# A change to a kernel

A Trainium2 kernel in raw Bass. Each change is traced through the code before it is run; then its result is given, and at the end why.

## The inputs

From the reference program:

~~~python
kernel_name = 'mk_xattn_ffn_d4_seqx_r8_9af2fc'
~~~

The reference program's inputs, by name, type and shape:

~~~text
x: float32 [16, 256, 128]
ctx_512: float32 [16, 1601, 64]
L0_xattn_Wk: float32 [128, 128]
L0_xattn_bk: float32 [128]
L0_xattn_Wq: float32 [128, 128]
L0_xattn_bq: float32 [128]
L0_xattn_Wv: float32 [128, 128]
L0_xattn_bv: float32 [128]
L0_xattn_Wck: float32 [64, 128]
L0_xattn_bck: float32 [128]
L0_xattn_Wcq: float32 [128, 128]
L0_xattn_bcq: float32 [128]
L0_xattn_Wcv: float32 [64, 128]
L0_xattn_bcv: float32 [128]
L0_xattn_Wp: float32 [128, 128]
L0_xattn_bp: float32 [128]
L0_ffn_hasher_w: float32 [32, 128]
L0_ffn_keys: float32 [32, 32]
L0_ffn_values_down: float32 [32, 128, 32]
L0_ffn_values_up: float32 [32, 32, 128]
L0_ffn_scale: float32 [1]
L1_xattn_Wq: float32 [128, 128]
L1_xattn_Wkv: float32 [256, 64]
L1_xattn_Wo: float32 [128, 128]
L1_ffn_w1: float32 [512, 128]
L1_ffn_conv_w: float32 [512, 1, 3]
L1_ffn_conv_b: float32 [512]
L1_ffn_w2: float32 [128, 512]
L2_xattn_ln1_g: float32 [128]
L2_xattn_ln1_b: float32 [128]
L2_xattn_ln2_g: float32 [128]
L2_xattn_ln2_b: float32 [128]
L2_xattn_a1_wq: float32 [16, 128, 32]
L2_xattn_a1_wk: float32 [16, 128, 32]
L2_xattn_a1_wv: float32 [16, 128, 32]
L2_xattn_a1_li1_w: float32 [512, 128]
L2_xattn_a1_li1_b: float32 [128]
L2_xattn_a1_lnx_g: float32 [128]
L2_xattn_a1_lnx_b: float32 [128]
L2_xattn_a1_lny_g: float32 [128]
L2_xattn_a1_lny_b: float32 [128]
L2_xattn_a1_ln3_g: float32 [128]
L2_xattn_a1_ln3_b: float32 [128]
L2_xattn_a1_li2_w: float32 [128, 512]
L2_xattn_a1_li2_b: float32 [512]
L2_xattn_a1_li3_w: float32 [512, 128]
L2_xattn_a1_li3_b: float32 [128]
L2_xattn_a2_wq: float32 [16, 128, 32]
L2_xattn_a2_wk: float32 [16, 64, 32]
L2_xattn_a2_wv: float32 [16, 64, 32]
L2_xattn_a2_li1_w: float32 [512, 128]
L2_xattn_a2_li1_b: float32 [128]
L2_xattn_a2_lnx_g: float32 [128]
L2_xattn_a2_lnx_b: float32 [128]
L2_xattn_a2_lny_g: float32 [64]
L2_xattn_a2_lny_b: float32 [64]
L2_xattn_a2_ln3_g: float32 [128]
L2_xattn_a2_ln3_b: float32 [128]
L2_xattn_a2_li2_w: float32 [128, 512]
L2_xattn_a2_li2_b: float32 [512]
L2_xattn_a2_li3_w: float32 [512, 128]
L2_xattn_a2_li3_b: float32 [128]
L2_ffn_Wg: float32 [8, 128]
L2_ffn_ln_scale: float32 [8, 128]
L2_ffn_ln_bias: float32 [8, 128]
L2_ffn_W1: float32 [8, 128, 32]
L2_ffn_b1: float32 [8, 32]
L2_ffn_W2: float32 [8, 32, 128]
L2_ffn_b2: float32 [8, 128]
L3_xattn_Wq: float32 [128, 128]
L3_xattn_bq: float32 [128]
L3_xattn_Wk: float32 [64, 128]
L3_xattn_bk: float32 [128]
L3_xattn_Wv: float32 [64, 128]
L3_xattn_bv: float32 [128]
L3_xattn_Wo: float32 [128, 128]
L3_xattn_bo: float32 [128]
L3_ffn_Wg: float32 [16, 128]
L3_ffn_We_gate: float32 [16, 64, 128]
L3_ffn_We_up: float32 [16, 64, 128]
L3_ffn_We_down: float32 [16, 128, 64]
L3_ffn_Ws_gate: float32 [256, 128]
L3_ffn_Ws_up: float32 [256, 128]
L3_ffn_Ws_down: float32 [128, 256]
L3_ffn_Wsg: float32 [1, 128]
~~~

## The kernel

This version passes the check below. Parts that the changes do not touch are left out, as marked.

~~~python
from contextlib import ExitStack
import concourse.bass as bass
from concourse import mybir
F32 = mybir.dt.float32
BF16 = mybir.dt.bfloat16
U32 = mybir.dt.uint32
ALU = mybir.AluOpType
ACT = mybir.ActivationFunctionType
AX = mybir.AxisListType
P = 128
BATCH, TOK, C, CC, NKEY = 16, 256, 128, 64, 1601
HEADS = 16
QUADS = HEADS // 4
QT = TOK // P
FTOK = 512
FT = FTOK // P
FSTEPS = BATCH * TOK // FTOK
# ... lines 18 to 29 left out
class Sems:
    def __init__(self, nc, ctx, stage, names):
        self.work = {n: ctx.enter_context(nc.semaphore(f"{stage}_{n}")) for n in names + ["iter_done"]}
        self.go = {e: ctx.enter_context(nc.semaphore(f"{stage}_go_{e}")) for e in ("pe", "act", "dve", "pool")}
    def __getitem__(self, name):
        return self.work[name]
    def end_iteration(self, eng, who):
        eng.drain().then_inc(self["iter_done"], 1)
        eng.wait_ge(self.go[who], 1)
        eng.sem_clear(self.go[who])
    def next_iteration(self, sp):
        sp.wait_ge(self["iter_done"], 4)
        nums = sorted(s.num for s in self.work.values())
        if nums[-1] - nums[0] + 1 == len(nums):
            sp.sem_clear(range(nums[0], nums[-1] + 1))
        else:
            for s in self.work.values():
                sp.sem_clear(s)
        for s in self.go.values():
            sp.sem_inc(s, 1)
class Chain:
    def __init__(self, eng, sem):
        self.eng, self.sem, self.n = eng, sem, 0
    def __call__(self, ins):
        ins.then_inc(self.sem, 1)
        self.n += 1
        self.eng.wait_ge(self.sem, self.n)
class Mem:
    def __init__(self, nc, ctx, stage):
        self.nc, self.ctx, self.stage = nc, ctx, stage
    def __call__(self, name, shape, dt=F32):
        return self.ctx.enter_context(self.nc.sbuf_tensor(f"{self.stage}_{name}", shape, dt))
def load_weights(nc, ctx, stage, pairs, prepare=None):
# ... lines 63 to 76 left out
def ln_stats(dve, S, L, tiles, rows=None):
    for t, x in enumerate(tiles):
        ins = dve.bn_stats(L.st[0:x.shape[0], t, :], x)
    L.chain(ins)
    for t, x in enumerate(tiles):
        ins = dve.bn_aggr(L.mv[0:x.shape[0], t, :], L.st[0:x.shape[0], t, :])
    ins.then_inc(S["ln_var"], 1)
    L.count += 1
    dve.wait_ge(S["ln_rstd"], L.count)
def ln_apply(dve, L, t, out, x):
    n = x.shape[0]
    return dve.tensor_scalar(out, x, L.mv[0:n, t, 0:1], L.rs[0:n, t, 0:1], ALU.subtract, ALU.mult)
def ln_rstd(pool, S, L, k, nt):
    pool.wait_ge(S["ln_var"], k + 1)
    pool.tensor_scalar(L.ve[:, 0:nt, :], L.mv[:, 0:nt, 1:2], EPS, None, ALU.add).then_inc(S["ln_eps"], 1)
    pool.wait_ge(S["ln_eps"], k + 1)
    pool.tensor_tensor(L.rs[:, 0:nt, :], L.ve[:, 0:nt, :], L.mh[:, 0:nt, :], ALU.pow).then_inc(S["ln_rstd"], 1)
LN_SEMS = ["ln_var", "ln_eps", "ln_rstd"]
# ... lines 95 to 97 left out
        self.st = sb("ln_st", [P, n, 6])
        self.mv = sb("ln_mv", [P, n, 2])
# ... lines 100 to 105 left out
    def begin(self, chain):
        self.chain, self.count = chain, 0
# ... lines 108 to 110 left out
        self.tiles, self.chunks = key_tiles(nk), key_chunks(nk)
# ... lines 112 to 119 left out
        self.S4, self.bank, self.ident = G.S4, G.bank, G.ident
# ... lines 121 to 136 left out
    steps = [(s, g, t) for s in sources for g in range(QUADS) for t in range(s.T)]
    end = len(steps)
    at, units_at = {}, {}
# ... lines 140 to 191 left out
    plan = []
    for n in range(max([end - 1] * with_core + [LAG8 - 1] + list(at) + list(units_at)) + 1):
        units = units_at.get(n, [])
# ... lines 195 to 253 left out
        j, rest = k // 2 % 2, k // 4
        return rest % QT, j, k % 2, rest // QT
def attention8(nc, G, stage, x_in, x_out, w, with_self):
# ... lines 257 to 267 left out
    with ExitStack() as ctx:
        sb = Mem(nc, ctx, stage)
# ... lines 270 to 273 left out
        x_res, res = sb("x_res", [P, QT, C]), sb("res", [P, QT, C])
# ... lines 275 to 286 left out
        L = LnMem(sb, QT)
# ... lines 288 to 291 left out
        W_sb = {n: sb(n, list(w[n].shape)) for n in names_w + names_b}
        by_dim = sb("by_dim", [P, P])
        turned = {n: sb(f"{n}_by_dim", list(w[n].shape)) for n in names_w if n[0:2] in ("wq", "wk")}
# ... lines 295 to 299 left out
        S = Sems(nc, ctx, stage, ["x_in", "ctx_in", "ahead_in", "x_res_in", "ln_done", "side_ps", "side_done", "part0", "left",
                                  "part1", "part2", "parts_out", "stacked_first", "stacked_rest", "max_in0", "max_in1", "max_scores0", "max_scores1",
                                  "max_taken", "max_rows", "scores0", "scores1", "probs", "masked", "pv", "heads_out",
                                  "x_out", "dve_own"] + LN_SEMS)
# ... lines 304 to 312 left out
        load_weights(nc, ctx, stage, [(W_sb[n][...], w[n]) for n in names_w + names_b], prepare)
        s_bias = ctx.enter_context(nc.semaphore(f"{stage}_bias"))
# ... lines 315 to 546 left out
        def seg_dve(dve, plan, n_turns, p, prev, cur, nxt, ahead):
            chain = Chain(dve, S["dve_own"])
            for e in plan:
                if e.kind == "unit":
                    qt, j, a, c = e.s.unit8(e.k)
                    bank = max_bank[e.u % 3]
# ... lines 553 to 645 left out
        with nc.Block() as block:
            @block.sync
            def _(sp):
                batches(sp, seg_sync)
            @block.tensor
            def _(pe):
                batches(pe, seg_pe)
            @block.scalar
            def _(act):
                batches(act, seg_act)
            @block.vector
            def _(dve):
                batches(dve, seg_dve)
            @block.gpsimd
            def _(pool):
# ... lines 661 to 679 left out
def schedule32(s, with_tail, with_core, with_next, with_ahead):
    steps = [(g, j) for g in range(QUADS) for j in range(len(s.pairs))]
    n_steps, per_quad = len(steps), len(s.pairs)
    at, units_at = {}, {}
    def put(i, slot, kind, **k):
        at.setdefault((i, slot), []).append(Ev(kind, **k))
    def prepare(i, slot, nxt, kind, **k):
        ahead = i < 0
        if with_next if nxt or ahead else with_core:
            i += n_steps * ahead
            where, key = (units_at, i) if kind == "unit" else (at, (i, slot))
# ... lines 691 to 707 left out
    else:
# ... lines 709 to 718 left out
        for quad in range(1, QUADS + 1):
# ... lines 720 to 723 left out
            slots = [i for i, n in ((-1, 5), (0, 5), (2, 5), (3, 5), (4, 4), (5, 4)) for _ in range(n)]
# ... lines 725 to 730 left out
    plan = []
    last = max([n_steps - 1] * with_core + [LAG32 - 1] * with_tail + [i for i, _ in at] + list(units_at))
    for i in range(last + 1):
        units, k = units_at.get(i, []), i - LAG32
# ... lines 735 to 797 left out
def heads32(nc, G, stage, x_in, x1_out, x_out, w, own):
    nk, cy = (TOK, C) if own else (NKEY, CC)
    s = Source32(nk, own)
    T = s.T
# ... lines 802 to 804 left out
    with ExitStack() as ctx:
        sb = Mem(nc, ctx, stage)
        x_sb = [sb(f"x{p}", [P, QT, C]) for p in range(2)]
        x_res, res = sb("x_res", [P, QT, C]), sb("res", [P, QT, C])
# ... lines 809 to 828 left out
        ones, ones_b = sb("ones", [P, D32]), sb("ones_b", [P, P], BF16)
        names_w = ["wq", "b_out", "lnx_g", "lnx_b"] + ["ln1_g", "ln1_b"] * own
        names_y = ["wk", "wv", "lny_g", "lny_b"]
        W_sb = {n: sb(n, list(w[n].shape)) for n in names_w}
        W_sb.update({n: sb(n, [P] + list(w[n].shape)[1:]) for n in names_y})
        w_out = sb("w_out", [P, QUADS, C])
        L = LnMem(sb, QT if own else T + QT)
# ... lines 836 to 839 left out
        S = Sems(nc, ctx, stage, ["x_in", "ctx_in", "ahead_in", "x_res_in", "x1", "x1_out", "ln_stats", "ln_done", "side_ps",
                                  "side_done", "cast", "max_scores0", "max_scores1", "max_taken", "max_rows", "scores0",
                                  "scores1", "scores2", "scores3", "probs", "added", "kept", "sums", "heads_out", "normed",
                                  "x_out", "dve_own", "ln_minus", "ln_shift"] + LN_SEMS)
# ... lines 844 to 855 left out
        load_weights(nc, ctx, stage, [(W_sb[n][...], w[n]) for n in names_w] + w_rows, prepare)
# ... lines 857 to 902 left out
        def seg_pe(pe, plan, p, prev, cur, nxt, ahead, then):
            for e in plan:
                if e.kind == "unit":
                    h, qt, c = s.unit32(e.k)
                    bank = max_bank[e.u % 2]
# ... lines 908 to 959 left out
                if e.kind == "sums":
# ... lines 961 to 964 left out
                    for h in range(4):
                        both = added[0:n, e.i % ADDS32, h, :] if t1 - t0 == 2 else probs[0:n, e.i % BUFS32, h, 0, :]
# ... lines 967 to 1027 left out
        def seg_act(act, plan, p, prev, cur, nxt, ahead, then):
            for e in plan:
# ... lines 1030 to 1051 left out
                if e.kind in SIDE32 and e.kind != "proj" and not (own and e.kind in ("turn", "v")):
# ... lines 1053 to 1066 left out
                    if e.kind == "ctx":
                        pairs = s.pairs[4 * e.j:4 * e.j + 4]
                        n = sum(t1 - t0 == 2 for t0, t1 in pairs) * P
                        ins = act.activation(yT[p][:, 4 * P * e.j:4 * P * e.j + n], side_bank[:, 0:n], ACT.Identity,
                                             bias=W_sb["lny_b"][:, 0:1], scale=W_sb["lny_g"][:, 0:1])
# ... lines 1072 to 1083 left out
        def seg_dve(dve, plan, p, prev, cur, nxt, ahead, then):
# ... lines 1085 to 1094 left out
            def apply(n, outs, xs):
# ... lines 1096 to 1099 left out
            for e in plan:
                if e.kind == "unit":
                    h, qt, c = s.unit32(e.k)
                    n, bank = s.chunks[c][1], max_bank[e.u % 2]
# ... lines 1104 to 1219 left out
        with nc.Block() as block:
            @block.sync
            def _(sp):
                batches(sp, seg_sync)
            @block.tensor
            def _(pe):
                batches(pe, seg_pe)
            @block.scalar
            def _(act):
                batches(act, seg_act)
            @block.vector
            def _(dve):
                batches(dve, seg_dve)
            @block.gpsimd
            def _(pool):
                batches(pool, seg_pool)
def token_tiles(x):
    return x.rearrange("b t c -> (b t) c").rearrange("(s t p) c -> s p t c", t=FT, p=P)
# ... lines 1238 to 1240 left out
def flat(t):
    return t.rearrange("p t c -> p (t c)")
def transpose_tiles(pe, bank, tiles, ident):
    for t, tile in enumerate(tiles):
        ins = pe.transpose(bank[0:tile.shape[1], t * P:(t + 1) * P], tile, ident[:, :])
    return ins
def mlp32(nc, G, stage, xo_in, skip_in, add_in, out, w, last_ln):
    KH = w["li2_w"].shape[1] // P
    with ExitStack() as ctx:
        sb = Mem(nc, ctx, stage)
        banks = Banks(G).all
        names_w = ["li2_w", "li2_b", "li3_w", "li3_b", "ln3_g", "ln3_b"] + ["ln2_g", "ln2_b"] * last_ln
        W_sb = {n: sb(n, list(w[n].shape)) for n in names_w}
        xo, skip, add, xn = (sb(n, [P, FT, C]) for n in ("xo", "skip", "add", "xn"))
        nT = sb("nT", [C, FTOK])
        hT = sb("hT", [P, KH, FTOK])
        L = LnMem(sb, FT)
        S = Sems(nc, ctx, stage, ["xo_in", "skip_in", "add_in", "xn", "xnT_ps", "nT", "h_ps", "h", "y_ps", "res",
                                  "x_out", "dve_own"] + LN_SEMS)
        load_weights(nc, ctx, stage, [(W_sb[n][...], w[n]) for n in names_w], L.prepare)
        with nc.Block() as block:
            @block.sync
            def _(sp):
# ... lines 1264 to 1269 left out
                    sp.dma_start(token_tiles(out)[i], xn[:, :, :]).then_inc(S["x_out"], 16)
# ... lines 1271 to 1273 left out
            def _(pe):
# ... lines 1275 to 1289 left out
            def _(act):
                with act.Fori(0, FSTEPS) as i:
# ... lines 1292 to 1294 left out
                    for k in range(KH):
                        act.wait_ge(S["h_ps"], k + 1)
                        act.activation(hT[:, k, :], banks[k], ACT.Gelu,
                                       bias=W_sb["li2_b"][:, k:k + 1]).then_inc(S["h"], 1)
                    S.end_iteration(act, "act")
            @block.vector
            def _(dve):
# ... lines 1302 to 1319 left out
                        dve.tensor_tensor(flat(xn[:, :, :]), flat(skip[:, :, :]), banks[5], ALU.add).then_inc(S["res"], 1)
# ... lines 1321 to 1334 left out
            def _(pool):
# ... lines 1336 to 1349 left out
def expert_plan(kind, nh):
    slots = {}
# ... lines 1352 to 1362 left out
        for pos, event in EXPERT_EVENTS[kind]:
            slots.setdefault(i * nh + pos, []).append((event, i, 0))
    return [e for n in sorted(slots) for e in slots[n]]
def experts(nc, G, stage, x_in, out, w, kind):
    K_TOP = {"hash": 4, "top1": 1, "shared": 2}[kind]
    E = {"hash": 32, "top1": 8, "shared": 16}[kind]
    EG = E + (kind == "shared")
    NH = w["w_down"].shape[1]
    top1 = kind == "top1"
    PARTS = 1 if top1 else 3
    TURNS = 3
    with ExitStack() as ctx:
        sb = Mem(nc, ctx, stage)
        banks = Banks(G).all
        names_w = {"hash": ["hasher", "keys", "scale"], "top1": ["gate", "ln_scale", "ln_bias", "b1", "b2"],
                   "shared": ["gate", "w_gate"]}[kind] + ["w_up", "w_down", "iota"]
        W_sb = {n: sb(n, list(w[n].shape)) for n in names_w}
        spread = sb("spread", [PARTS * EG, NH * P])
        spread_g = spread if top1 else sb("spread_b", [PARTS * EG, NH * P], BF16)
        ident_b = sb("ident_b", [P, P], BF16)
        x = [sb(f"x{j}", [P, FT, C]) for j in range(4)]
        res = [sb(f"res{j}", [P, FT, C]) for j in range(2)]
        z = [sb(f"z{j}", [P, FT, C]) for j in range(2)]
        xh = [sb(f"xh{j}", [P, FT, C]) for j in range(2)] if top1 else None
        zT = [sb(f"zT{j}", [C, FTOK]) for j in range(TURNS)]
# ... lines 1388 to 1395 left out
        gates, rest = sb("gates", [P, FT, EG]), sb("rest", [P, FT, EG])
# ... lines 1397 to 1400 left out
        L = LnMem(sb, FT)
        S = Sems(nc, ctx, stage, ["x_in0", "x_in1", "x_in2", "x_in3", "z", "xh", "xz", "zT_ps", "zT", "xhT_ps", "xhT", "hash_ps",
                                  "hash", "logits_ps", "logits", "best", "weight", "gates", "parts", "gT_ps", "gT", "up_ps",
                                  "act", "h", "down", "res", "x_out0", "x_out1", "dve_own", "pool_own"] + LN_SEMS)
# ... lines 1405 to 1407 left out
        load_weights(nc, ctx, stage, [(W_sb[n][...], w[n]) for n in names_w]
                     + [(spread[j * EG:(j + 1) * EG, :], w["spread"]) for j in range(PARTS)], prepare)
        if top1:
            s_bias = ctx.enter_context(nc.semaphore(f"{stage}_bias"))
            HID = NH * P // E
            with nc.Block() as block:
                @block.tensor
                def _(pe):
# ... lines 1416 to 1422 left out
                def _(dve):
# ... lines 1424 to 1426 left out
                    for e in range(E):
                        w1 = W_sb["w_up"][:, e * HID:(e + 1) * HID]
                        dve.tensor_scalar(w1, w1, W_sb["ln_scale"][:, e:e + 1], None, ALU.mult)
        keys = W_sb["keys" if kind == "hash" else "gate"]
        plan = expert_plan(kind, NH)
# ... lines 1432 to 1439 left out
        with nc.Block() as block:
            @block.sync
            def _(sp):
# ... lines 1443 to 1453 left out
            def _(pe):
                for event, i, k in plan:
# ... lines 1456 to 1486 left out
                        transpose_tiles(pe, banks[0], [z[i % 2][:, t, :] for t in range(FT)], G.ident).then_inc(S["zT_ps"], 1)
                    if event == "hash":
                        pe.wait_ge(S["zT"], i + 1)
                        pe.matmul(banks[0][0:32, :], W_sb["hasher"][:, :], zT[i % TURNS][:, :],
                                  start=True, stop=True).then_inc(S["hash_ps"], 1)
                    if event == "logits":
                        if kind == "hash":
                            pe.wait_ge(S["hash"], i + 1)
                        else:
                            pe.wait_ge(S["zT"], i + 1)
# ... lines 1497 to 1501 left out
                    if event == "again_turn":
                        pe.wait_ge(S["xh"], i + 1)
                        pe.wait_ge(S["logits"], i + 1)
                        transpose_tiles(pe, banks[0], [xh[i % 2][:, t, :] for t in range(FT)], G.ident).then_inc(S["xhT_ps"], 1)
                    if event == "gates_turn":
                        pe.wait_ge(S["logits"], i + 1)
                        if top1:
                            pe.wait_ge(S["gates"], i + 1)
                            pe.wait_ge(S["xhT"], i + 1)
                            transpose_tiles(pe, banks[0], [gates[:, t, :] for t in range(FT)], G.ident).then_inc(S["gT_ps"], 1)
# ... lines 1512 to 1519 left out
            def _(act):
                for event, i, k in plan:
# ... lines 1522 to 1531 left out
                    if event in ("turned", "again_turned", "gates_turned") and i >= TURNS:
                        act.wait_ge(S["down"], (i - TURNS) * NH + 1)
                        act.wait_ge(S["up_ps"], (i - TURNS + 1) * NH)
                    if event == "turned":
                        act.wait_ge(S["zT_ps"], i + 1)
                        act.activation(zT[i % TURNS][:, :], banks[0], ACT.Copy).then_inc(S["zT"], 1)
                    if event == "hashed":
                        act.wait_ge(S["hash_ps"], i + 1)
                        act.activation(hashT[:, :], banks[0][0:32, :], ACT.Copy).then_inc(S["hash"], 1)
                    if event == "again_turned":
                        act.wait_ge(S["xhT_ps"], i + 1)
                        act.activation(xhT[i % TURNS][:, :], banks[0], ACT.Copy).then_inc(S["xhT"], 1)
# ... lines 1544 to 1549 left out
                    if event == "gates_turned":
                        act.wait_ge(S["gT_ps"], i + 1)
                        act.activation(gatesT[i % TURNS][:, :], banks[0][0:PARTS * EG, :], ACT.Copy).then_inc(S["gT"], 1)
                S.end_iteration(act, "act")
            @block.vector
            def _(dve):
# ... lines 1556 to 1558 left out
                for event, i, k in plan:
                    kk = i * NH + k
                    if event == "hidden":
                        dve.wait_ge(S["act"], kk + 1)
                        if kk >= 4:
                            dve.wait_ge(S["down"], kk - 3)
# ... lines 1565 to 1567 left out
                        dve.tensor_tensor(hT[:, kk % 4, :], a, tb[1], ALU.mult).then_inc(S["h"], 1)
                    if event == "out":
                        dve.wait_ge(S["down"], (i + 1) * NH)
                        if i >= 2:
                            dve.wait_ge(S[f"x_out{i % 2}"], 16 * (i // 2))
# ... lines 1573 to 1578 left out
                        ins.then_inc(S["res"], 1)
                    if event in ("ln", "ln_again"):
                        if event == "ln":
                            dve.wait_ge(S[f"x_in{i % 4}"], 16 * (i // 4 + 1))
# ... lines 1583 to 1592 left out
                        ins.then_inc(S["ln_var"], 1)
                    if event in ("apply", "apply_again"):
                        dve.wait_ge(S["ln_rstd"], n_ln * i + 1 + (event == "apply_again"))
                        if i >= 2:
                            dve.wait_ge(S["zT_ps" if event == "apply" else "xhT_ps"], i - 1)
                            if event == "apply" and kind == "hash":
                                dve.wait_ge(S["xz"], i - 1)
                        to, src = (z, x[i % 4]) if event == "apply" else (xh, z[i % 2])
                        for t in range(FT):
                            ins = ln_apply(dve, L, t, to[i % 2][:, t, :], src[:, t, :])
                        ins.then_inc(S["z" if event == "apply" else "xh"], 1)
                    if event == "pick":
# ... lines 1605 to 1608 left out
                        dve.tensor_copy(flat(logits[:, :, :]), banks[0][:, 0:FT * EG]).then_inc(S["logits"], 1)
# ... lines 1610 to 1615 left out
                        if not top1:
                            dve.tensor_tensor(shifted[:, :, :], best[:, :, :], best[:, :, 0:1].to_broadcast([P, FT, 8]),
                                              ALU.subtract).then_inc(S["best"], 1)
# ... lines 1619 to 1626 left out
                        else:
                            chain(dve.tensor_tensor(term[:, :, :, :], numbers.to_broadcast([P, FT, K_TOP, E]),
                                                    best_f[:, :, 0:K_TOP, :].to_broadcast([P, FT, K_TOP, E]), ALU.is_equal))
                    if event == "gates":
# ... lines 1631 to 1633 left out
                        chain(dve.tensor_reduce(total[:, :, :], weight[:, :, 0:K_TOP], AX.X, ALU.add))
                        if kind == "shared":
                            chain(dve.tensor_scalar(sig[:, :, :], sig[:, :, :], 1.0, None, ALU.add))
                            dve.reciprocal(gates[:, :, E:EG], sig[:, :, :])
                        chain(dve.reciprocal(inv[:, :, :], total[:, :, :]))
                        chain(dve.tensor_tensor(share[:, :, :, 0], weight[:, :, :], inv[:, :, :].to_broadcast([P, FT, 8]), ALU.mult))
                        chain(dve.tensor_tensor(term[:, :, :, :], term[:, :, :, :],
                                                share[:, :, 0:K_TOP, :].to_broadcast([P, FT, K_TOP, E]), ALU.mult))
                        dve.tensor_reduce(gates[:, :, 0:E], term[:, :, :, :].rearrange("p t k e -> p t e k"), AX.X,
                                          ALU.add).then_inc(S["gates"], 1)
                S.end_iteration(dve, "dve")
            @block.gpsimd
            def _(pool):
                chain = Chain(pool, S["pool_own"])
                for event, i, k in plan:
                    if event in ("ln", "ln_again"):
                        ln_rstd(pool, S, L, n_ln * i + (event == "ln_again"), FT)
                    if event == "apply" and kind == "hash":
                        pool.wait_ge(S["z"], i + 1)
                        pool.tensor_tensor(flat(x[i % 4][:, :, :]), flat(x[i % 4][:, :, :]), flat(z[i % 2][:, :, :]),
                                           ALU.add).then_inc(S["xz"], 1)
                    if event == "parts":
                        pool.wait_ge(S["gates"], i + 1)
                        if i >= 1:
                            pool.wait_ge(S["gT_ps"], i)
                        part = [gate_parts[:, :, j * EG:(j + 1) * EG] for j in range(3)]
                        chain(pool.tensor_copy(part[0], gates[:, :, :]))
                        chain(pool.tensor_tensor(rest[:, :, :], gates[:, :, :], part[0], ALU.subtract))
                        chain(pool.tensor_copy(part[1], rest[:, :, :]))
                        chain(pool.tensor_tensor(rest[:, :, :], rest[:, :, :], part[1], ALU.subtract))
# ... lines 1664 to 1694 stand in the diff
            def _(pe):
# ... lines 1696 to 1701 stand in the diff
                both = [W_sb["w1"][:, :], W_sb["w2"][:, :, :].rearrange("p k c -> p (k c)")]
# ... lines 1703 to 1820 stand in the diff
    x = [d["x"]] + [scratch(f"x_after_{i}") for i in range(7)] + [out]
    own_x1, own_xo, mid_x, cross_xo = (scratch(n) for n in ("own_x1", "own_xo", "mid_x", "cross_xo"))
    attention8(nc, G, "a0", x[0], x[1], sub("a0_"), True)
    experts(nc, G, "f0", x[1], x[2], sub("f0_"), "hash")
    attention8(nc, G, "a1", x[2], x[3], sub("a1_"), False)
    bit_ffn(nc, G, "f1", x[3], x[4], sub("f1_"))
    heads32(nc, G, "own", x[4], own_x1, own_xo, sub("own_"), True)
    mlp32(nc, G, "own_mlp", own_xo, own_x1, None, mid_x, sub("own_"), True)
    heads32(nc, G, "cross", mid_x, None, cross_xo, sub("cross_"), False)
    mlp32(nc, G, "cross_mlp", cross_xo, mid_x, x[4], x[5], sub("cross_"), False)
    experts(nc, G, "f2", x[5], x[6], sub("f2_"), "top1")
    attention8(nc, G, "a3", x[6], x[7], sub("a3_"), False)
    experts(nc, G, "f3", x[7], x[8], sub("f3_"), "shared")
class Globals:
    pass
def program(nc, d, out):
    with ExitStack() as ctx:
        G = Globals()
        G.S4 = ctx.enter_context(nc.psum_tensor("scores_ps", [P, 2, 2, 512], F32))
        G.bank = [ctx.enter_context(nc.psum_tensor(f"bank{i}", [P, 512], F32)) for i in range(4)]
        sb = Mem(nc, ctx, "shared")
        G.ident = sb("ident", [P, P])
        G.spread32 = sb("spread32", [97, 97])
        G.past = sb("past", [P, QT, TOK])
        load_weights(nc, ctx, "shared", [(G.ident[:, :], d["ident"]),
                                         (G.spread32[:, :], d["spread32"]), (G.past[:, :, :], d["past"])])
        G.ctxT, G.ctx = d["ctxT"], d["ctx_512"]
        G.row_of = d["row_of"]
        sub = lambda pre: {k[len(pre):]: v for k, v in d.items() if k.startswith(pre)}
        stages(nc, G, d, sub, out)
def layout(i):
# ... lines 1852 to 1854 left out
    a["ident"] = np.eye(P, dtype=f)
# ... lines 1856 to 1880 left out
    for stage, pre in (("own_", "L2_xattn_a1_"), ("cross_", "L2_xattn_a2_")):
        for m in "qkv":
            a[stage + "w" + m] = i[pre + "w" + m].transpose(1, 0, 2).reshape(i[pre + "w" + m].shape[1], -1)
# ... lines 1884 to 1899 left out
    def down(v):
# ... lines 1901 to 1936 left out
~~~

## The check

Each version is built for the chip and then run in the instruction-level simulator with its race detector on. The run must end, and the outputs must be finite and agree with the reference within bounds. A version can fail by a data race, a semaphore race, a deadlock, NaN or inf, wrong values, a read of memory that it has not written, or a refusal by the build. The simulator fills memory that was never written with NaN and refuses most reads of bytes that still belong to an earlier tile. The race detector takes semaphore waits and drains, with what follows from them, as order. Queue order serves between TensorE's matmuls and transposes, except in the row-tile case below; on another engine it does not order a compute instruction's write after an earlier compute instruction's read, whatever the distance. It also counts as data races, when nothing orders them, two engines on one PSUM bank and 32-partition quadrant, reads included; two matmuls from different row tiles of one tiling mode into one bank and quadrant; and two Pool instructions in which different Q7 cores both read or both write the same 16 partitions, the cores being counted from each operand's start partition. A wait on an engine's compute instruction covers its earlier compute instructions. Most reads of SBUF or PSUM bytes last written under another tensor's name are refused, padding included.

## Change 1, to the kernel above

~~~diff
--- before.py
+++ after.py
@@ -1664,31 +1664,69 @@
                         pool.tensor_copy(part[2], rest[:, :, :]).then_inc(S["parts"], 1)
                 S.end_iteration(pool, "pool")
 ROUND = 1.5 * 2.0 ** 23
+BIT_EVENTS = [(-6, "ln"), (-5, "apply"), (-4, "range"), (-3, "quantise"), (-2, "turn"), (-2, "turned"), (4, "steps"), (10, "out")]
+def bit_plan():
+    slots = {}
+    for i in range(FSTEPS):
+        for t in range(FT):
+            slots.setdefault(i * FT + t, []).append(("conv", i, t))
+    for i in range(FSTEPS):
+        for t in range(FT):
+            slots.setdefault(i * FT + t + 1, []).append(("top", i, t))
+    for i in range(FSTEPS):
+        for pos, event in BIT_EVENTS:
+            slots.setdefault(i * FT + pos, []).append((event, i, 0))
+        for t in range(FT):
+            slots.setdefault(i * FT + 5 + t, []).append(("round", i, t))
+            slots.setdefault(i * FT + 6 + t, []).append(("back", i, t))
+            slots.setdefault(i * FT + 7 + t, []).append(("down", i, t))
+    order = ("conv", "round", "back", "down", "turn", "turned", "top", "ln", "apply", "range", "quantise", "steps", "out")
+    return [e for n in sorted(slots) for e in sorted(slots[n], key=lambda e: order.index(e[0]))]
 def bit_ffn(nc, G, stage, x_in, out, w):
-    KH = w["w1"].shape[1] // P
+    HID = w["w1"].shape[1]
+    KH = HID // P
     NB = FTOK // TOK
+    PER_B = TOK // P
+    AHEAD = 4
     with ExitStack() as ctx:
         sb = Mem(nc, ctx, stage)
         banks = Banks(G).all
         W_sb = {n: sb(n, list(w[n].shape)) for n in ("w1", "w2", "conv_w", "conv_b")}
-        x, z, res = (sb(n, [P, FT, C]) for n in ("x", "z", "res"))
+        x = [sb(f"x{j}", [P, FT, C]) for j in range(AHEAD)]
+        z, res = ([sb(f"{n}{j}", [P, FT, C]) for j in range(2)] for n in ("z", "res"))
         top, unit, per = (sb(n, [P, FT, 1]) for n in ("top", "unit", "per"))
-        zT = sb("zT", [C, FTOK])
-        hp = sb("hp", [P, KH, NB, TOK + 2])
-        cv = sb("cv", [P, KH, NB, TOK])
-        sT = sb("sT", [P, KH, FTOK])
-        s_tok = sb("s_tok", [P, FT, KH * P])
+        s_top, s_unit, s_step = (sb(n, [P, FT, 1]) for n in ("s_top", "s_unit", "s_step"))
+        s_per = [sb(f"s_per{j}", [P, FT, 1]) for j in range(2)]
+        zT = [sb(f"zT{j}", [C, NB, TOK + 2]) for j in range(2)]
+        s = [sb(f"s{j}", [P, FT, HID]) for j in range(2)]
+        q = sb("q", [P, 2, HID], BF16)
+        qT = sb("qT", [P, 2, HID], BF16)
         ones = sb("ones", [P, P])
         wsum, wall, wstep, wper = (sb(n, [P, 2]) for n in ("wsum", "wall", "wstep", "wper"))
+        tap = [sb(f"tap{j}", [C, HID]) for j in range(3)]
+        diag = sb("diag", [P, 3, KH, P])
+        w2_b = sb("w2_b", [P, KH, C], BF16)
+        ident_b = sb("ident_b", [P, P], BF16)
+        bias_rest = sb("bias_rest", [P, KH])
+        bias_parts = sb("bias_parts", [P, KH, 3], BF16)
+        bias_row = sb("bias_row", [3, HID], BF16)
+        ones_b = sb("ones_b", [3, P], BF16)
+        less = sb("less", [P, 1])
         L = LnMem(sb, FT)
-        S = Sems(nc, ctx, stage, ["x_in", "z", "zT_ps", "zT", "h_ps", "hp", "cv", "sT", "st_ps", "s_tok", "sq", "sqT_ps",
-                                  "sqT", "y_ps", "res", "x_out", "dve_own"] + LN_SEMS)
+        S = Sems(nc, ctx, stage, [f"x_in{j}" for j in range(AHEAD)]
+                 + ["z", "zq", "zT_ps", "zT", "cv_ps", "s", "top", "units", "whole", "q", "qT_ps", "qT", "y_ps", "res", "x_out0",
+                    "x_out1", "dve_own"] + LN_SEMS)
         def prepare(pool, chain):
-            chain(pool.memset(hp[:, :, :, :], 0.0))
+            for j in range(2):
+                chain(pool.memset(zT[j][:, :, :], 0.0))
             chain(pool.memset(ones[:, :], 1.0))
+            chain(pool.memset(ones_b[:, :], 1.0))
+            chain(pool.memset(less[:, :], -ROUND))
+            chain(pool.tensor_copy(ident_b[:, :], G.ident[:, :]))
             L.prepare(pool, chain)
         load_weights(nc, ctx, stage, [(W_sb[n][...], w[n]) for n in W_sb], prepare)
-        s_sum, s_all = (ctx.enter_context(nc.semaphore(f"{stage}_{n}")) for n in ("wsum", "wall"))
+        s_sum, s_all, s_diag, s_taps, s_parts, s_bias = (ctx.enter_context(nc.semaphore(f"{stage}_{n}"))
+                                                         for n in ("wsum", "wall", "diag", "taps", "bparts", "bias"))
         s_own = ctx.enter_context(nc.semaphore(f"{stage}_wown"))
         with nc.Block() as block:
             @block.tensor
@@ -1696,6 +1734,17 @@
                 pe.wait_ge(s_sum, 1)
                 pe.sem_clear(s_sum)
                 pe.matmul(banks[0][:, 0:2], ones[:, :], wsum[:, :], start=True, stop=True).then_inc(s_all, 1)
+                pe.wait_ge(s_diag, 1)
+                pe.sem_clear(s_diag)
+                for j in range(3):
+                    for k in range(KH):
+                        ins = pe.matmul(banks[1 + j][:, k * P:(k + 1) * P], ones[:, :], diag[:, j, k, :], start=True, stop=True)
+                ins.then_inc(s_taps, 1)
+                pe.wait_ge(s_parts, 1)
+                pe.sem_clear(s_parts)
+                for k in range(KH):
+                    ins = pe.matmul(banks[4][0:3, k * P:(k + 1) * P], bias_parts[:, k, :], ident_b[:, :], start=True, stop=True)
+                ins.then_inc(s_bias, 1)
             @block.vector
             def _(dve):
                 chain = Chain(dve, s_own)
@@ -1703,118 +1752,190 @@
                 for j, m in enumerate(both):
                     ins = dve.tensor_reduce(wsum[:, j:j + 1], m, AX.X, ALU.add, apply_absolute_value=True)
                 ins.then_inc(s_sum, 1)
+                for j in range(3):
+                    for k in range(KH):
+                        ins = dve.tensor_scalar(diag[:, j, k, :], G.ident[:, :], W_sb["conv_w"][:, k, j:j + 1], None, ALU.mult)
+                ins.then_inc(s_diag, 1)
+                rest = W_sb["conv_b"][:, :]
+                for j in range(3):
+                    chain(dve.tensor_copy(bias_parts[:, :, j], rest))
+                    if j < 2:
+                        chain(dve.tensor_tensor(bias_rest[:, :], rest, bias_parts[:, :, j], ALU.subtract))
+                        rest = bias_rest[:, :]
+                dve.drain().then_inc(s_parts, 1)
                 dve.wait_ge(s_all, 1)
                 dve.sem_clear(s_all)
-                chain(dve.tensor_scalar(wper[:, :], banks[0][:, 0:2], 1.0 / (KH * P * C), 1e-5, ALU.mult, ALU.max))
+                chain(dve.tensor_scalar(wper[:, :], banks[0][:, 0:2], 1.0 / (HID * C), 1e-5, ALU.mult, ALU.max))
                 chain(dve.reciprocal(wstep[:, :], wper[:, :]))
                 for j, m in enumerate(both):
                     chain(dve.tensor_scalar(m, m, wstep[:, j:j + 1], ROUND, ALU.mult, ALU.add))
                     chain(dve.tensor_scalar(m, m, ROUND, 1.0, ALU.subtract, ALU.min))
-                    chain(dve.tensor_scalar(m, m, -1.0, wper[:, j:j + 1], ALU.max, ALU.mult))
+                chain(dve.tensor_scalar(both[0], both[0], -1.0, wper[:, 0:1], ALU.max, ALU.mult))
+                dve.tensor_scalar(w2_b[:, :, :].rearrange("p k c -> p (k c)"), both[1], -1.0, None, ALU.max)
+                dve.wait_ge(s_taps, 1)
+                dve.sem_clear(s_taps)
+                for j in range(3):
+                    dve.tensor_tensor(tap[j][:, :], both[0], banks[1 + j], ALU.mult)
+                dve.wait_ge(s_bias, 1)
+                dve.sem_clear(s_bias)
+                dve.tensor_copy(bias_row[:, :], banks[4][0:3, :])
                 dve.sem_clear(s_own)
-        def quantise(dve, chain, tiles):
-            for t, m in enumerate(tiles):
-                ins = dve.tensor_reduce(top[:, t, :], m, AX.X, ALU.max, apply_absolute_value=True)
-            chain(ins)
-            chain(dve.tensor_scalar(top[:, :, :], top[:, :, :], 1e-5, None, ALU.max))
-            chain(dve.reciprocal(unit[:, :, :], top[:, :, :]))
-            chain(dve.tensor_scalar(unit[:, :, :], unit[:, :, :], 127.0, None, ALU.mult))
-            chain(dve.reciprocal(per[:, :, :], unit[:, :, :]))
-            for t, m in enumerate(tiles):
-                ins = dve.tensor_scalar(m, m, unit[:, t, :], ROUND, ALU.mult, ALU.add)
-            chain(ins)
-            for t, m in enumerate(tiles):
-                ins = dve.tensor_scalar(m, m, ROUND, 127.0, ALU.subtract, ALU.min)
-            chain(ins)
-            for t, m in enumerate(tiles):
-                ins = dve.tensor_scalar(m, m, -128.0, per[:, t, :], ALU.max, ALU.mult)
-            return ins
+        plan = bit_plan()
+        def wide(v):
+            return v[:, :, :].to_broadcast([P, FT, C])
         with nc.Block() as block:
             @block.sync
             def _(sp):
-                with sp.Fori(0, FSTEPS) as i:
-                    sp.dma_start(x[:, :, :], token_tiles(x_in)[i]).then_inc(S["x_in"], 16)
-                    sp.wait_ge(S["res"], 1)
-                    sp.dma_start(token_tiles(out)[i], res[:, :, :]).then_inc(S["x_out"], 16)
-                    sp.wait_ge(S["x_out"], 16)
-                    S.next_iteration(sp)
+                for i in range(AHEAD):
+                    sp.dma_start(x[i][:, :, :], token_tiles(x_in)[i]).then_inc(S[f"x_in{i}"], 16)
+                for i in range(FSTEPS):
+                    sp.wait_ge(S["res"], i + 1)
+                    sp.dma_start(token_tiles(out)[i], res[i % 2][:, :, :]).then_inc(S[f"x_out{i % 2}"], 16)
+                    if i + AHEAD < FSTEPS:
+                        sp.dma_start(x[i % AHEAD][:, :, :], token_tiles(x_in)[i + AHEAD]).then_inc(S[f"x_in{i % AHEAD}"], 16)
+                for j in range(2):
+                    sp.wait_ge(S[f"x_out{j}"], 16 * (FSTEPS // 2))
+                S.next_iteration(sp)
             @block.tensor
             def _(pe):
-                with pe.Fori(0, FSTEPS) as i:
-                    pe.wait_ge(S["z"], 1)
-                    transpose_tiles(pe, banks[4], [z[:, t, :] for t in range(FT)], G.ident).then_inc(S["zT_ps"], 1)
-                    pe.wait_ge(S["zT"], 1)
-                    for k in range(KH):
-                        pe.matmul(banks[k], W_sb["w1"][:, k * P:(k + 1) * P], zT[:, :], start=True, stop=True).then_inc(S["h_ps"], 1)
-                    pe.wait_ge(S["hp"], KH)
-                    pe.wait_ge(S["sT"], KH)
-                    for t in range(FT):
+                for event, i, t in plan:
+                    n = i * FT + t
+                    if event == "turn":
+                        pe.wait_ge(S["zq"], i + 1)
+                        if i >= 1:
+                            pe.wait_ge(S["zT"], i)
+                        transpose_tiles(pe, banks[0], [z[i % 2][:, t, :] for t in range(FT)], G.ident).then_inc(S["zT_ps"], 1)
+                    if event == "conv":
+                        if t == 0:
+                            pe.wait_ge(S["zT"], i + 1)
+                        if n >= 4:
+                            pe.wait_ge(S["s"], n - 3)
+                        bank = banks[2 + n % 4]
+                        pe.matmul(bank, ones_b[:, :], bias_row[:, :], start=True, stop=False)
+                        for j in range(3):
+                            at = t % PER_B * P + j
+                            ins = pe.matmul(bank, zT[i % 2][:, t // PER_B, at:at + P], tap[j][:, :], start=False, stop=(j == 2))
+                        ins.then_inc(S["cv_ps"], 1)
+                    if event == "back":
+                        pe.wait_ge(S["q"], n + 1)
+                        if n >= 2:
+                            pe.wait_ge(S["qT"], n - 1)
                         for k in range(KH):
-                            ins = pe.transpose(banks[t][:, k * P:(k + 1) * P], sT[:, k, t * P:(t + 1) * P], G.ident[:, :])
-                        ins.then_inc(S["st_ps"], 1)
-                    pe.wait_ge(S["sq"], 1)
-                    for k in range(KH):
-                        for t in range(FT):
-                            ins = pe.transpose(banks[4 + k][:, t * P:(t + 1) * P], s_tok[:, t, k * P:(k + 1) * P], G.ident[:, :])
-                        ins.then_inc(S["sqT_ps"], 1)
-                    pe.wait_ge(S["sqT"], KH)
-                    for t in range(FT):
+                            ins = pe.matmul(banks[6 + n % 2][:, k * P:(k + 1) * P], q[:, n % 2, k * P:(k + 1) * P], ident_b[:, :],
+                                            start=True, stop=True)
+                        ins.then_inc(S["qT_ps"], 1)
+                    if event == "down":
+                        pe.wait_ge(S["qT"], n + 1)
+                        if t == 0 and i >= 1:
+                            pe.wait_ge(S["res"], i)
                         for k in range(KH):
-                            ins = pe.matmul(banks[0][:, t * C:(t + 1) * C], sT[:, k, t * P:(t + 1) * P], W_sb["w2"][:, k, :],
+                            ins = pe.matmul(banks[1][:, t * C:(t + 1) * C], qT[:, n % 2, k * P:(k + 1) * P], w2_b[:, k, :],
                                             start=(k == 0), stop=(k == KH - 1))
-                    ins.then_inc(S["y_ps"], 1)
-                    S.end_iteration(pe, "pe")
+                        ins.then_inc(S["y_ps"], 1)
+                S.end_iteration(pe, "pe")
             @block.scalar
             def _(act):
-                with act.Fori(0, FSTEPS) as i:
-                    act.wait_ge(S["zT_ps"], 1)
-                    act.activation(zT[:, :], banks[4], ACT.Copy).then_inc(S["zT"], 1)
-                    for k in range(KH):
-                        act.wait_ge(S["h_ps"], k + 1)
-                        act.activation(hp[:, k, :, 1:TOK + 1], banks[k].rearrange("p (b t) -> p b t", b=NB),
-                                       ACT.Copy).then_inc(S["hp"], 1)
-                    for k in range(KH):
-                        act.wait_ge(S["cv"], k + 1)
-                        act.activation(sT[:, k, :], cv[:, k, :, :].rearrange("p b t -> p (b t)"), ACT.Silu,
-                                       bias=W_sb["conv_b"][:, k:k + 1]).then_inc(S["sT"], 1)
-                    for t in range(FT):
-                        act.wait_ge(S["st_ps"], t + 1)
-                        act.activation(s_tok[:, t, :], banks[t], ACT.Copy).then_inc(S["s_tok"], 1)
-                    for k in range(KH):
-                        act.wait_ge(S["sqT_ps"], k + 1)
-                        act.activation(sT[:, k, :], banks[4 + k], ACT.Copy).then_inc(S["sqT"], 1)
-                    S.end_iteration(act, "act")
+                for event, i, t in plan:
+                    n = i * FT + t
+                    if event == "turned":
+                        act.wait_ge(S["zT_ps"], i + 1)
+                        if i >= 2:
+                            act.wait_ge(S["cv_ps"], (i - 1) * FT)
+                        act.activation(zT[i % 2][:, :, 1:TOK + 1], banks[0].rearrange("p (b t) -> p b t", b=NB),
+                                       ACT.Copy).then_inc(S["zT"], 1)
+                    if event == "conv":
+                        act.wait_ge(S["cv_ps"], n + 1)
+                        if n >= 2 * FT:
+                            act.wait_ge(S["q"], n - 2 * FT + 1)
+                        act.activation(s[i % 2][:, t, :], banks[2 + n % 4], ACT.Silu).then_inc(S["s"], 1)
+                    if event == "round":
+                        act.wait_ge(S["whole"], n + 1)
+                        if n >= 2:
+                            act.wait_ge(S["qT_ps"], n - 1)
+                        act.activation(q[:, n % 2, :], s[i % 2][:, t, :], ACT.Identity, bias=less[:, 0:1]).then_inc(S["q"], 1)
+                    if event == "back":
+                        act.wait_ge(S["qT_ps"], n + 1)
+                        if n >= 2:
+                            act.wait_ge(S["y_ps"], n - 1)
+                        act.activation(qT[:, n % 2, :], banks[6 + n % 2], ACT.Copy).then_inc(S["qT"], 1)
+                S.end_iteration(act, "act")
             @block.vector
             def _(dve):
-                with dve.Fori(0, FSTEPS) as i:
-                    chain = Chain(dve, S["dve_own"])
-                    L.begin(chain)
-                    dve.wait_ge(S["x_in"], 16)
-                    ln_stats(dve, S, L, [x[:, t, :] for t in range(FT)])
-                    for t in range(FT):
-                        ins = ln_apply(dve, L, t, z[:, t, :], x[:, t, :])
-                    chain(ins)
-                    quantise(dve, chain, [z[:, t, :] for t in range(FT)]).then_inc(S["z"], 1)
-                    for k in range(KH):
-                        dve.wait_ge(S["hp"], k + 1)
-                        chain(dve.tensor_scalar(cv[:, k, :, :], hp[:, k, :, 0:TOK], W_sb["conv_w"][:, k, 0:1], None, ALU.mult))
-                        for j in (1, 2):
-                            ins = dve.scalar_tensor_tensor(out=cv[:, k, :, :], in0=hp[:, k, :, j:j + TOK],
-                                                           scalar=W_sb["conv_w"][:, k, j:j + 1], in1=cv[:, k, :, :],
+                chain = Chain(dve, S["dve_own"])
+                for event, i, t in plan:
+                    n = i * FT + t
+                    if event == "ln":
+                        dve.wait_ge(S[f"x_in{i % AHEAD}"], 16 * (i // AHEAD + 1))
+                        if i >= 1:
+                            dve.wait_ge(S["z"], i)
+                        for t in range(FT):
+                            ins = dve.bn_stats(L.st[:, t, :], x[i % AHEAD][:, t, :])
+                        chain(ins)
+                        for t in range(FT):
+                            ins = dve.bn_aggr(L.mv[:, t, :], L.st[:, t, :])
+                        ins.then_inc(S["ln_var"], 1)
+                    if event == "apply":
+                        dve.wait_ge(S["ln_rstd"], i + 1)
+                        if i >= 2:
+                            dve.wait_ge(S["zT_ps"], i - 1)
+                        for t in range(FT):
+                            ins = ln_apply(dve, L, t, z[i % 2][:, t, :], x[i % AHEAD][:, t, :])
+                        ins.then_inc(S["z"], 1)
+                    if event == "range":
+                        dve.wait_ge(S["z"], i + 1)
+                        if i >= 1:
+                            dve.wait_ge(S["zq"], i)
+                        chain(dve.tensor_reduce(top[:, :, 0], z[i % 2][:, :, :], AX.X, ALU.max, apply_absolute_value=True))
+                        chain(dve.tensor_scalar(top[:, :, :], top[:, :, :], 1e-5, None, ALU.max))
+                        chain(dve.reciprocal(unit[:, :, :], top[:, :, :]))
+                        chain(dve.tensor_scalar(unit[:, :, :], unit[:, :, :], 127.0, None, ALU.mult))
+                        chain(dve.reciprocal(per[:, :, :], unit[:, :, :]))
+                    if event == "quantise":
+                        m = z[i % 2][:, :, :]
+                        chain(dve.tensor_tensor(m, m, wide(unit), ALU.mult))
+                        chain(dve.tensor_scalar(m, m, ROUND, None, ALU.add))
+                        chain(dve.tensor_scalar(m, m, ROUND, 127.0, ALU.subtract, ALU.min))
+                        for t in range(FT):
+                            ins = dve.tensor_scalar(z[i % 2][:, t, :], z[i % 2][:, t, :], -128.0, per[:, t, :], ALU.max, ALU.mult)
+                        ins.then_inc(S["zq"], 1)
+                    if event == "top":
+                        dve.wait_ge(S["s"], n + 1)
+                        if t == 0 and i >= 1:
+                            dve.wait_ge(S["units"], i)
+                        dve.tensor_reduce(s_top[:, t, :], s[i % 2][:, t, :], AX.X, ALU.max,
+                                          apply_absolute_value=True).then_inc(S["top"], 1)
+                    if event == "steps":
+                        dve.wait_ge(S["top"], (i + 1) * FT)
+                        if i >= 1:
+                            dve.wait_ge(S["whole"], i * FT)
+                        if i >= 2:
+                            dve.wait_ge(S["res"], i - 1)
+                        chain(dve.tensor_scalar(s_top[:, :, :], s_top[:, :, :], 1e-5, None, ALU.max))
+                        chain(dve.reciprocal(s_unit[:, :, :], s_top[:, :, :]))
+                        chain(dve.tensor_scalar(s_unit[:, :, :], s_unit[:, :, :], 127.0, None, ALU.mult))
+                        chain(dve.reciprocal(s_step[:, :, :], s_unit[:, :, :]))
+                        dve.tensor_scalar(s_per[i % 2][:, :, :], s_step[:, :, :], wper[:, 1:2], None, ALU.mult).then_inc(S["units"], 1)
+                    if event == "round":
+                        m = s[i % 2][:, t, :]
+                        chain(dve.tensor_scalar(m, m, s_unit[:, t, :], 127.0, ALU.mult, ALU.min))
+                        dve.tensor_scalar(m, m, -128.0, ROUND, ALU.max, ALU.add).then_inc(S["whole"], 1)
+                    if event == "out":
+                        dve.wait_ge(S["y_ps"], (i + 1) * FT)
+                        dve.wait_ge(S["units"], i + 1)
+                        if i >= 2:
+                            dve.wait_ge(S[f"x_out{i % 2}"], 16 * (i // 2))
+                        for t in range(FT):
+                            ins = dve.scalar_tensor_tensor(out=res[i % 2][:, t, :], in0=banks[1][:, t * C:(t + 1) * C],
+                                                           scalar=s_per[i % 2][:, t, :], in1=x[i % AHEAD][:, t, :],
                                                            op0=ALU.mult, op1=ALU.add)
-                            if j == 1:
-                                chain(ins)
-                        ins.then_inc(S["cv"], 1)
-                    dve.wait_ge(S["s_tok"], FT)
-                    quantise(dve, chain, [s_tok[:, t, :] for t in range(FT)]).then_inc(S["sq"], 1)
-                    dve.wait_ge(S["y_ps"], 1)
-                    dve.tensor_tensor(flat(res[:, :, :]), banks[0], flat(x[:, :, :]), ALU.add).then_inc(S["res"], 1)
-                    S.end_iteration(dve, "dve")
+                        ins.then_inc(S["res"], 1)
+                S.end_iteration(dve, "dve")
             @block.gpsimd
             def _(pool):
-                with pool.Fori(0, FSTEPS) as i:
-                    ln_rstd(pool, S, L, 0, FT)
-                    S.end_iteration(pool, "pool")
+                for event, i, t in plan:
+                    if event == "ln":
+                        ln_rstd(pool, S, L, i, FT)
+                S.end_iteration(pool, "pool")
 def stages(nc, G, d, sub, out):
     def scratch(name):
         return nc.dram_tensor(f"{name}_dram", [BATCH, TOK, C], F32, kind="Internal").ap()
~~~

### Trace

1. The diff, hunk by hunk.
- `BIT_EVENTS` and `bit_plan` replace the Fori body with an unrolled plan of events placed in slots. A fixed `order` sorts the events within a slot.
- Buffers: `x` becomes four tiles (`AHEAD = 4`). `z`, `res`, `zT`, `s` and `s_per` become pairs. `q` and `qT` are bf16. `tap`, `diag`, `w2_b`, `ident_b`, the bias tiles and `less` are new; `hp`, `cv`, `sT` and `s_tok` go.
- Semaphores: `x_in0..3`, `x_out0/1`, the per-tile counters, and `s_diag`, `s_taps`, `s_parts`, `s_bias`.
- Setup: conv taps are broadcast through banks 1-3, bias parts are turned through bank 4, and the convolution is folded into `tap`.
- Main block: banks 0 (turn), 1 (down), 2-5 (conv) and 6-7 (back) are used. All five engines walk the plan, or for SP a plain loop.

2. Setup operands. `ones.T @ diag[:, j, k, :]` puts `conv_w` of hidden k*128+c in column c on every partition, so `tap[j] = both[0] * banks[1 + j]` has one PSUM input and shape [128, 512]. `bias_parts[:, k, :]` (K=128, M=3) against `ident_b` gives [3, 128] per k. Three bf16 parts rebuild the fp32 bias, each copy and subtract being chained. `dve.drain().then_inc(s_parts, 1)` publishes them.

3. Do setup waits cover the PSUM reads? Bank 0 is read after `s_all`, banks 1-3 after `s_taps`, bank 4 after `s_bias`, each increment sitting on the last matmul concerned. The final `tensor_copy(bias_row...)` carries no increment; its readers are in the next Block. The top1 expert setup also ends in unsignalled `tensor_scalar` writes read in a later Block, but the Block's exit code is not printed, so this stays a small unseen point.

4. Arithmetic. `zT` has zero columns 0 and 257 from the memset, and the slice `at:at + P` with at = (t%2)*128+j gives tokens shifted by j-1, as `hp` did. Highest end is 128+2+128 = 258 = TOK+2, in bounds. In `round`, min 127, max -128, then adding ROUND rounds to the same integers as before. ACT subtracts ROUND through `less`, leaving integers of at most 128 in size, exact in bf16. `w2_b` holds -1, 0 or 1, and `s_per` carries `wper[:, 1:2]`. Values agree with the old computation.

5. Reuse of `s`, `q` and `qT`. Conv n=8 on ACT rewrites `s[0][:, 0]` after `q` >= 1, that is round n=0. Round n=2 waits `qT_ps` >= 1 before rewriting `q[:, 0]`. Back n=2 waits `y_ps` >= 1 before rewriting `qT[:, 0]`. PE back n=2 waits `qT` >= 1 before bank 6. Conv n=4 waits `s` >= 1 before bank 2. Each count names the exact earlier user.

6. DVE write-after-read cases. Is `s_unit` overwritten while rounds still read it? `steps` i waits `whole` >= 4i. `s_top` at t=0 waits `units` >= i. `per` is guarded by `zq` >= i, `L.mv` and `L.rs` by `z` >= i, and `z` by `zT_ps` >= i-1. `s_per[i % 2]` is guarded by `res` >= i-1. All hold.

7. Bank 1: four disjoint column groups, each finished before the next start. `start=True` clears bits and not data, as the Trainium skill's PSUM page states. Down of i+1 at t=0 waits `res` >= i+1, after `out` i has read the bank.

8. DVE's slot sequence at the start. `ln` i sits at 4i-6: i=0 at -6, i=1 at -2, i=2 at 2, i=3 at 6, i=4 at 10. `out` i sits at 4i+10: i=0 at 10, i=1 at 14. The first three `ln` steps after i=0 need only `x_in1`, `x_in2`, `x_in3` >= 16, filled by SP's initial four loads, plus `z` >= i from earlier `apply` events at -5, -1, 3.

9. Can `ln` 4 find its input? It runs `dve.wait_ge(S[f"x_in{i % AHEAD}"], 16 * (i // AHEAD + 1))`, which is `x_in0` >= 32. Initial loads leave `x_in0` at 16. The second load is issued in SP's loop at i=0, after `sp.wait_ge(S["res"], i + 1)`, so it needs `res` >= 1. The only increment of `res` is the one ending `out` on DVE.

10. Which comes first in slot 10? The sort is `key=lambda e: order.index(e[0])`, and `order` ends `"top", "ln", "apply", "range", "quantise", "steps", "out"`. `ln` has index 7 and `out` index 12, so (`ln`, 4) precedes (`out`, 0) in the plan. Insertion order does not matter, since the keys differ. DVE therefore blocks on `x_in0` >= 32 with `out` 0 behind it in its own stream. SP waits for `res` >= 1. Nothing else increments either semaphore.

11. Could another engine free it? PE reaches down n=3 in slot 10 and raises `y_ps` to 4, but `out` 0, which would use that, is behind `ln` 4 on DVE. ACT continues until it needs `whole` from DVE rounds and stops. Pool waits for `ln_var` >= 5, which follows `ln` 4's wait. The cycle is DVE -> `x_in0` -> SP -> `res` -> DVE, whatever the timing.

12. Could an earlier failure pre-empt it? The new matmul with K=3 into a conv bank is followed by K=128 fp32 ones in the same group. They start on the same row, and they are not two different row tiles of one tiling mode. Space: `s` 16 KiB, `x` 8, `diag` 6, `tap` 6, `z` and `res` 8, the rest about 16 KiB, with `hp`, `cv`, `sT` and `s_tok` (about 32 KiB) gone. No refusal is visible.

13. Weighing: data, banks and values close. The slot-10 order makes DVE wait for a load that depends on its own later `out` 0, certain on every schedule. The unsignalled end of setup is only an unseen detail. The forecast is a deadlock in `bit_ffn`, at step 4's layer-norm event.

Verdict before the run: it deadlocks (chance of passing: 3 in 100).

### Result

The version deadlocked.

~~~text
DeadlockException: Deadlock detected!
simulate(): machine quiescent with 21 timeline(s) still parked — deadlock:
  core 0 I-29611: parked on SemWait { wait: SyncWait { sync_type: semaphore, id: 239, ant_name: Some("f1_res"), wait_mode: sem_ge_imm, wait_value: Some(1), wait_reg: None }, receive_overhead_ns: 0 }
  core 0 I-29778: parked on SemWait { wait: SyncWait { sync_type: semaphore, id: 239, ant_name: Some("f1_res"), wait_mode: sem_ge_imm, wait_value: Some(1), wait_reg: None }, receive_overhead_ns: 29 }
  core 0 I-30281: parked on SemWait { wait: SyncWait { sync_type: semaphore, id: 234, ant_name: Some("f1_whole"), wait_mode: sem_ge_imm, wait_value: Some(7), wait_reg: None }, receive_overhead_ns: 4 }
  core 0 I-30730: parked on SemWait { wait: SyncWait { sync_type: semaphore, id: 222, ant_name: Some("f1_x_in0"), wait_mode: sem_ge_imm, wait_value: Some(32), wait_reg: None }, receive_overhead_ns: 11 }
  core 0 I-31160: parked on SemWait { wait: SyncWait { sync_type: semaphore, id: 243, ant_name: Some("f1_ln_var"), wait_mode: sem_ge_imm, wait_value: Some(5), wait_reg: None }, receive_overhead_ns: 35 }
[cut]
~~~

## Trying a fix

Step 10 found this fault: DVE is parked on `f1_x_in0` at 32, SP and PE on `f1_res` at 1, ACT on `f1_whole` at 7, Pool on `f1_ln_var` at 5; the list is cut. `out` must sort before `ln`.

~~~diff
--- before.py
+++ after.py
@@ -1681,5 +1681,5 @@
             slots.setdefault(i * FT + 6 + t, []).append(("back", i, t))
             slots.setdefault(i * FT + 7 + t, []).append(("down", i, t))
-    order = ("conv", "round", "back", "down", "turn", "turned", "top", "ln", "apply", "range", "quantise", "steps", "out")
+    order = ("conv", "round", "back", "down", "turn", "turned", "top", "out", "ln", "apply", "range", "quantise", "steps")
     return [e for n in sorted(slots) for e in sorted(slots[n], key=lambda e: order.index(e[0]))]
 def bit_ffn(nc, G, stage, x_in, out, w):
~~~

`out` 0 needs `y_ps` at 4, which PE reaches in slot 10 using only DVE work up to the round of slot 9. It then raises `res`, SP reloads `x[0]`, and `ln` 4 proceeds; each later pair repeats this four slots on. Buffers and counts stay unchanged, and `steps` 2 still follows `out` 0. The remaining risk is a hidden race or wrong value past slot 10, or at the unprinted Block exit. Chance of passing: 91 in 100.

The patched version passed the check.

The run confirms that `bit_ffn` now ends and its values agree; the patched version was not run on a chip. The patch cures the fault and gives up no overlap: of the DVE events that `out` now sorts ahead of, only `ln` shares a slot with it, from `ln` 4 on, and it needs that output first. "`out` must sort before `ln`" is too strong: `(9, "out")` also breaks the cycle by the code.

## Why change 1 failed

The deciding rule is in the code: in-order waits in the DVE and SP streams form a cycle. Before the change SP issued each load at the start of a Fori pass, before waiting for `res`, and no layer norm of a later step stood ahead of an output. A chip would hang too (not run); the Trainium skill's page on debugging hangs lists an unsatisfiable set of semaphore waits as a cause.

The trace in hindsight. The forecast was right. Steps 9 and 10 decided it, and step 11 traced the other engines correctly. Step 3 rested on the unprinted Block exit for the unsignalled setup writes; the patched version keeps those lines and passes, so the checker does not object. Its pass likewise shows that the operands, space and values weighed in steps 4 to 7 and 12 satisfy the check. That settles nothing about the chip.

To carry over. When a Fori body is unrolled into a software-pipelined plan with N prefetch buffers, take the first step that reuses a buffer and follow what its wait depends on, through every engine. Each event in that chain that the waiting engine itself runs must come earlier in its own stream, including the sort order within a shared slot.
